# A change to a kernel

A Trainium2 kernel in Tile for eight cores. Each change is traced through the code before it is run; then its result is given, and at the end why.

## The inputs

From the reference program:

~~~python
kernel_name = 'mk_audio_tower_d1_tok_audfeat1024_r4_b59509'
~~~

The reference program's inputs, by name, type and shape, before any split over the cores:

~~~text
x: bfloat16 [64, 1, 750]
L0_tok_w1: bfloat16 [32, 1, 15]
L0_tok_b1: bfloat16 [32]
L0_tok_w2: bfloat16 [64, 32, 7]
L0_tok_b2: bfloat16 [64]
L0_tok_w3: bfloat16 [256, 64, 9]
L0_tok_b3: bfloat16 [256]
L0_tok_w4: bfloat16 [256, 8, 3]
L0_tok_b4: bfloat16 [256]
L0_tok_w5: bfloat16 [256, 256, 1]
L0_tok_b5: bfloat16 [256]
L0_tok_rope_freqs: bfloat16 [8]
L0_tok_norm_w: bfloat16 [256]
L0_attn_w_qkv: bfloat16 [256, 3072]
L0_attn_w_out: bfloat16 [1024, 256]
L0_attn_b_out: bfloat16 [256]
L0_attn_ln_gamma: bfloat16 [256]
L0_attn_ln_beta: bfloat16 [256]
L0_ffn_Wg: bfloat16 [256, 8]
L0_ffn_W1: bfloat16 [8, 256, 512]
L0_ffn_W2: bfloat16 [8, 512, 256]
~~~

## The kernel

This version passes the check below.

~~~python
import numpy as np
import ml_dtypes
import concourse.bass as bass
import concourse.tile as tile
from concourse import mybir
BF = mybir.dt.bfloat16
F32 = mybir.dt.float32
ACT = mybir.ActivationFunctionType
ALU = mybir.AluOpType
AX = mybir.AxisListType
CORES = ("core_a", "core_b", "hbm")
def input_shard_spec():
    return {"x": (CORES, None, None)}
def _consts():
    p = np.arange(128)
    gmask = ((p[:, None] % 32) // 8 == np.arange(32)[None, :] // 8).astype(np.float32)
    pswap = np.zeros((128, 128), np.float32)
    pswap[p, p ^ 1] = 1.0
    ma = np.zeros((128, 4, 32), np.float32)
    mb = np.zeros((128, 4, 20), np.float32)
    for b in range(4):
        for r in range(20):
            if r % 4 == b:
                ma[b, :, r] = 1.0
            else:
                mb[b, :, r] = -1.0e9
    oh = np.zeros((128, 8), np.float32)
    oh[p, (p % 16) // 2] = 1.0
    iota = np.tile(np.arange(8, dtype=np.float32), (128, 1))
    sgn = np.where(p % 2 == 0, 1.0, -1.0).astype(np.float32)[:, None]
    cols = [gmask, oh, iota, sgn, sgn], [pswap, ma.reshape(128, 128), mb.reshape(128, 80)]
    return [np.ascontiguousarray(np.concatenate(c, 1)).astype(ml_dtypes.bfloat16) for c in cols]
def kernel(tc, ins, outs):
    ET = mybir.EngineType
    with tc.manual_schedule(engines={ET.SP, ET.Activation, ET.DVE, ET.PE, ET.Pool}):
        _body(tc, ins, outs)
def _body(tc, ins, outs):
    nc = tc.nc
    V, S, G, T = nc.vector, nc.scalar, nc.gpsimd, nc.tensor
    out = outs[0]
    c1_d, c2_d = (nc.inline_tensor(c, name=f"c{i}_d") for i, c in enumerate(_consts()))
    def dap(name, offset, ap):
        return bass.AP(tensor=ins[name][:].tensor, offset=offset, ap=ap)
    def bc(ap, axis, n):
        a = [list(v) for v in ap.ap]
        a.insert(axis, [0, n])
        return bass.AP(tensor=ap.tensor, offset=ap.offset, ap=a)
    def bcol(ap):
        return bass.AP(tensor=ap.tensor, offset=ap.offset, ap=[list(ap.ap[0]), [0, 128]])
    with tc.sbuf_pool(name="sb", bufs=1) as sb:
        pools = []
        def push(name):
            pools.append(tc.psum_pool(name=name, bufs=1))
            pools.append(pools[-1].__enter__())
        def pop():
            pools.pop()
            pools.pop().__exit__(None, None, None)
        def t_(shape, dt, name):
            return sb.tile(shape, dt, name=name)
        def pt(name, dt=F32, bufs=4):
            return pools[-1].tile([128, 512 if dt == F32 else 1024], dt, name=name, tag="p", bufs=bufs)
        def pa(name, dt=F32, pool=1):
            return pools[pool].tile([128, 4, 512 if dt == F32 else 1024], dt, name=name, tag="A", bufs=1)
        def p8(name, dt=F32):
            return pt(name, dt, 8)
        fl = lambda x: x[:].rearrange("p a b -> p (a b)")
        f2 = lambda x: x.rearrange("p m n -> p (m n)")
        frow = t_([128, 8], BF, "frow")
        xs = t_([8, 840], BF, "xs")
        w1p = t_([32, 64], BF, "w1p")
        w2n = t_([64, 32, 7], BF, "w2n")
        w3n = t_([128, 2, 64, 9], BF, "w3n")
        w3r = t_([128, 9, 64], BF, "w3r")
        w3T = [t_([128, 4, 128], BF, f"w3T{m}") for m in range(2)]
        w3l = [t_([128, 128], BF, f"w3l{m}") for m in range(2)]
        w4n = t_([128, 2, 8, 3], BF, "w4n")
        w5n = t_([128, 2, 256], BF, "w5n")
        c1 = t_([128, 50], BF, "c1")
        c2 = t_([128, 336], BF, "c2")
        brow1 = t_([128, 128], BF, "brow1")
        brow2 = t_([128, 128], BF, "brow2")
        brow = t_([128, 1024], BF, "brow")
        nwp = t_([128, 2], BF, "nwp")
        gb = t_([128, 2, 2], BF, "gb")
        wg = t_([128, 2, 8], BF, "wg")
        wout = t_([128, 8, 256], BF, "wout")
        wqk = t_([128, 2, 2048], BF, "wqk")
        wvv = t_([128, 2, 1024], BF, "wvv")
        w1s = t_([128, 8, 2, 512], BF, "w1s")
        w2s = t_([128, 8, 4, 256], BF, "w2s")
        pswap, maskA, maskB = c2[:, 0:128], c2[:, 128:256], c2[:, 256:336]
        gmask, onehot, iota8, sgn = c1[:, 0:32], c1[:, 32:40], c1[0:40, 40:48], c1[:, 48:49]
        It = t_([128, 128], BF, "It")
        I = It[:]
        bmt = t_([128, 200], BF, "bmt")
        bm = bmt[:]
        onesA = t_([128, 128], BF, "onesA")
        onesB = t_([128, 128], BF, "onesB")
        onesN = t_([128, 128], BF, "onesN")
        one1 = t_([128, 32], BF, "one1")
        h2s = t_([128, 30, 8], BF, "h2s")
        h3p = t_([128, 2, 2, 7, 4], BF, "h3p")
        n1T = t_([128, 2, 2, 32], BF, "n1T")
        E = t_([128, 2, 8, 32], BF, "E")
        w2c = t_([128, 256], BF, "w2c")
        browc = t_([128, 256], BF, "browc")
        eps = t_([128, 4], F32, "eps")
        tc_ = t_([128, 2, 5, 8], F32, "tc_")
        S.preload_act_table_set("trig_and_small")
        ld = nc.sync.dma_start
        def vec_ld(q, out_, nm_):
            q(out=out_, in_=dap(nm_, 0, [[1, 128], [128, 2]]))
        def brow_ld(q, i, nm_):
            q(out=brow[0:1, 256 * i:256 + 256 * i], in_=dap(nm_, 0, [[0, 1], [1, 256]]))
        gd = G.dma_start
        gd(out=w2n[:], in_=ins["L0_tok_w2"][:, :, :])
        V.memset(w1p[:], 0.0)
        V.memset(xs[:, 0:32], 0.0)
        V.memset(xs[:, 780:840], 0.0)
        gd(out=w1p[:, 24:39], in_=ins["L0_tok_w1"][:, 0, :])
        ld(out=frow[:], in_=dap("L0_tok_rope_freqs", 0, [[0, 128], [1, 8]]))
        ld(out=xs[:, 31:781], in_=ins["x"][:, 0, :])
        V.memset(It[:], 1.0)
        V.memset(brow1[:], 0.0)
        G.affine_select(out=It[:], in_=It[:], pattern=[[-1, 128]], compare_op=ALU.is_equal, fill=0.0, base=0, channel_multiplier=1)
        V.memset(brow1[32:33, 0:96], -1.0e4)
        V.memset(brow1[64:65, 32:128], -1.0e4)
        V.memset(brow2[:], 0.0)
        gd(out=brow2[0:1, :].rearrange("o (r c) -> o r c", r=2), in_=dap("L0_tok_b2", 0, [[0, 1], [0, 2], [1, 64]]))
        for m in range(2):
            ld(out=w3n[:, m], in_=ins["L0_tok_w3"][128 * m:128 * m + 128, :, :])
        ld(out=brow1[0:1, :].rearrange("o (r c) -> o r c", r=4), in_=dap("L0_tok_b1", 0, [[0, 1], [0, 4], [1, 32]]))
        wq = ins["L0_attn_w_qkv"]
        ld(out=wqk[:, 0, 0:1024], in_=wq[0:128, 0:1024])
        ld(out=c1[:], in_=c1_d[:, :])
        ld(out=w4n[:], in_=ins["L0_tok_w4"][:, :, :].rearrange("(m p) c t -> p m c t", p=128))
        ld(out=wqk[:, 0, 1024:2048], in_=wq[0:128, 1024:2048])
        ld(out=w5n[:], in_=ins["L0_tok_w5"][:, :, 0].rearrange("(m p) c -> p m c", p=128))
        ld(out=c2[:], in_=c2_d[:, :])
        ld(out=wqk[:, 1], in_=wq[128:256, 0:2048])
        V.memset(brow[:], 0.0)
        vec_ld(gd, nwp[:], "L0_tok_norm_w")
        for i, nm_ in enumerate(("L0_tok_b3", "L0_tok_b4", "L0_tok_b5")):
            brow_ld(gd, i, nm_)
        for i, nm_ in enumerate(("L0_attn_ln_gamma", "L0_attn_ln_beta")):
            vec_ld(ld, gb[:, i, :], nm_)
        brow_ld(ld, 3, "L0_attn_b_out")
        ld(out=wg[:], in_=ins["L0_ffn_Wg"][:, :].rearrange("(k p) e -> p k e", p=128))
        ld(out=wout[:], in_=ins["L0_attn_w_out"][:, :].rearrange("(c p) n -> p c n", p=128))
        ld(out=wvv[:], in_=wq[:, 2048:3072].rearrange("(k p) n -> p k n", p=128))
        for i in range(4):
            ld(out=w1s[:, 2 * i:2 * i + 2], in_=ins["L0_ffn_W1"][2 * i:2 * i + 2, :, :].rearrange("e (k p) n -> p e k n", p=128))
        for i, n in ((0, 2), (2, 2), (4, 2), (6, 1), (7, 1)):
            ld(out=w2s[:, i:i + n], in_=ins["L0_ffn_W2"][i:i + n, :, :].rearrange("e (k p) n -> p e k n", p=128))
        for k in range(2):
            for t in range(5):
                V.memset(tc_[:, k, t, :], float(t / (2 * np.pi * (k + 1))))
        zt = t_([128, 80], F32, "zt")
        zr = t_([128, 80], F32, "zr")
        sn = t_([128, 10, 8], F32, "sn")
        V.tensor_tensor(out=zt[:].rearrange("p (a f) -> p a f", f=8), in0=tc_[:].rearrange("p k t f -> p (k t) f"), in1=bc(frow[:], 1, 10), op=ALU.mult)
        V.memset(bm, 0.0)
        V.tensor_scalar(out=zr[:], in0=zt[:], scalar1=12582912.0, scalar2=-12582912.0, op0=ALU.add, op1=ALU.add)
        V.memset(w2c[:], 0.0)
        V.tensor_tensor(out=zr[:], in0=zt[:], in1=zr[:], op=ALU.subtract)
        V.memset(bmt[0:1, :], 1.0)
        V.memset(bmt[32:33, 0:8], 1.0)
        V.memset(bmt[64:65, 192:200], 1.0)
        V.memset(h2s[:], 0.0)
        for m in range(2):
            V.memset(w3l[m][:], 0.0)
        S.activation(out=sn[:].rearrange("p a f -> p (a f)"), in_=zr[:], func=ACT.Sin, scale=6.283185)
        S.preload_act_table_set("gelu_and_others")
        push("ps0")
        w3p = w3n[:].rearrange("p m c t -> p m t c")
        w2p = w2n[:].rearrange("m c t -> m t c")
        w3f = w3r[:].rearrange("p t c -> p (t c)")
        pX = p8("pX", BF)
        for g in range(25):
            T.transpose(pX[0:39, 8 * g:8 * g + 8], xs[:, 32 * g:32 * g + 39], I[0:8, 0:8])
        xT = t_([128, 200], BF, "xT")
        V.memset(xT[:], 0.0)
        w1T = t_([128, 128], BF, "w1T")
        V.memset(w1T[:], 0.0)
        V.tensor_copy(out=xT[0:39, :], in_=pX[0:39, 0:200])
        pW = p8("pW", BF)
        for j in range(4):
            T.transpose(pW[0:39, 32 * j:32 * j + 32], w1p[:, 24 - 8 * j:63 - 8 * j], I[0:32, 0:32])
        V.tensor_copy(out=w1T[0:39, :], in_=pW[0:39, 0:128])
        G.tensor_copy(out=w3r[:], in_=w3p[:, 1])
        pB0 = p8("pB0", BF)
        def t0(a, k):
            T.transpose(pB0[64 * k:64 * k + 64, a * 128:a * 128 + 128], w3p[:, 0, 2 * a + k, :], I)
        p1 = p8("p1")
        pW2_ = p8("pW2_", BF)
        for k in range(7):
            o = 128 if k < 4 else 64
            T.transpose(pW2_[32 * (k % 4):32 * (k % 4) + 32, o:o + 64], w2p[:, k, :], I[0:64, 0:64])
        V.tensor_copy(out=w2c[:, 128:192], in_=pW2_[:, 128:192])
        V.tensor_copy(out=w2c[0:96, 64:128], in_=pW2_[0:96, 64:128])
        T.matmul(p1[:, 0:200], lhsT=brow1[:], rhs=bm, start=True, stop=False)
        T.matmul(p1[:, 0:200], lhsT=w1T[:], rhs=xT[:], start=False, stop=True)
        h1 = t_([128, 25, 8], BF, "h1")
        S.activation(out=fl(h1), in_=p1[:, 0:200], func=ACT.Gelu)
        def w3_out(m, pB, copy):
            copy(out=w3T[m][:].rearrange("p a n -> p (a n)"), in_=pB[:, 0:512])
            copy(out=w3l[m][0:64, :], in_=pB[0:64, 512:640])
        for a in range(4):
            for k in range(2):
                t0(a, k)
        T.transpose(pB0[0:64, 512:640], w3p[:, 0, 8, :], I)
        p2 = p8("p2")
        T.matmul(p2[:, 0:184], lhsT=brow2[:], rhs=bm[:, 0:184], start=True, stop=False)
        for i, o in enumerate((128, 64, 0)):
            T.matmul(p2[:, 0:184], lhsT=w2c[:, o:o + 128], rhs=h1[:, i:i + 23, :].rearrange("p u b -> p (u b)"), start=False, stop=i == 2)
        w3_out(0, pB0, S.copy)
        S.activation(out=h2s[:, 4:27, :].rearrange("p u b -> p (u b)"), in_=p2[:, 0:184], func=ACT.Gelu)
        cf = t_([128, 10, 8], F32, "cf")
        cs = t_([128, 10], F32, "cs")
        cq = t_([128, 5], F32, "cq")
        nwq = t_([128, 2], F32, "nwq")
        nwf = t_([128, 2], F32, "nwf")
        cA = t_([128, 2, 2, 5, 4], BF, "cA")
        sB = t_([128, 2, 2, 5, 4], BF, "sB")
        pB1 = p8("pB1", BF)
        for a in range(4):
            T.transpose(pB1[:, a * 128:a * 128 + 128], w3f[:, 128 * a:128 * a + 128], I)
        T.transpose(pB1[0:64, 512:640], w3f[:, 512:576], I)
        V.memset(h3p[:], 0.0)
        w4b = t_([128, 2, 3, 32], BF, "w4b")
        w4c = t_([128, 6, 32], BF, "w4c")
        w4T = t_([128, 6, 128], BF, "w4T")
        V.memset(w4T[:], 0.0)
        for m in range(2):
            V.tensor_tensor(
                out=w4b[:, m].rearrange("p t (g i) -> p t g i", i=8), in0=bc(w4n[:, m].rearrange("p c t -> p t c"), 2, 4),
                in1=bc(gmask.rearrange("p (g i) -> p g i", i=8), 1, 3), op=ALU.mult)
        V.tensor_tensor(out=cf[:], in0=sn[:], in1=bc(onehot, 1, 10), op=ALU.mult)
        V.transpose(w4c[:].rearrange("p a n -> p (a n)"), w4b[:].rearrange("p m t n -> p (m t n)"))
        for q in range(4):
            V.tensor_copy(out=w4T[32 * q:32 * q + 32, :, 32 * q:32 * q + 32], in_=w4c[32 * q:32 * q + 32, :, :])
        w3_out(1, pB1, V.tensor_copy)
        V.tensor_reduce(out=cs[:], in_=cf[:], axis=AX.X, op=ALU.add)
        w5T = t_([128, 2, 256], BF, "w5T")
        pB3 = p8("pB3", BF)
        for k in range(2):
            for m in range(2):
                T.transpose(pB3[:, k * 256 + m * 128:k * 256 + m * 128 + 128], w5n[:, m, 128 * k:128 * k + 128], I)
        pN = p8("pN")
        T.matmul(pN[:, 0:2], lhsT=pswap, rhs=nwp[:], start=True, stop=True)
        S.copy(out=fl(w5T), in_=pB3[:, 0:512])
        p3 = p8("p3")
        h2v = h2s[:].rearrange("p q (h b) -> p q h b", h=2)
        for m in range(2):
            T.matmul(p3[:, 40 * m:40 * m + 40], lhsT=brow[:, 128 * m:128 + 128 * m], rhs=bm[:, 0:40], start=True, stop=False)
            o = p3[:, 40 * m:40 * m + 40].rearrange("p (h v b) -> p h v b", h=2, v=5)
            for a in range(4):
                r = h2v[:, 2 * a:2 * a + 21:5, :, :].rearrange("p q h b -> p h q b")
                T.matmul(o, lhsT=w3T[m][:, a, :], rhs=r, start=False, stop=False)
            r = h2v[:, 8:29:5, :, :].rearrange("p q h b -> p h q b")
            T.matmul(o, lhsT=w3l[m][:], rhs=r, start=False, stop=True)
        h3f = h3p[:].rearrange("p m h v b -> p m h (v b)")
        S.activation(out=h3f[:, :, :, 4:24], in_=p3[:, 0:80].rearrange("p (m h n) -> p m h n", m=2, h=2), func=ACT.Gelu)
        ex4 = lambda a: bc(bc(a, 2, 4), 1, 2)
        V.scalar_tensor_tensor(out=cq[:], in0=cs[:, 5:10], scalar=-2.0, in1=cs[:, 5:10], op0=ALU.mult, op1=ALU.mult)
        V.tensor_scalar(out=nwf[:], in0=nwp[:], scalar1=1.0, scalar2=None, op0=ALU.mult)
        V.tensor_scalar(out=cq[:], in0=cq[:], scalar1=1.0, scalar2=None, op0=ALU.add)
        V.tensor_scalar(out=nwq[:], in0=pN[:, 0:2], scalar1=sgn, scalar2=None, op0=ALU.mult)
        for m in range(2):
            V.tensor_scalar(out=cA[:, m], in0=ex4(cq[:]), scalar1=nwf[:, m:m + 1], scalar2=None, op0=ALU.mult)
        for m in range(2):
            V.tensor_scalar(out=sB[:, m], in0=ex4(cs[:, 0:5]), scalar1=nwq[:, m:m + 1], scalar2=None, op0=ALU.mult)
        cAf = cA[:].rearrange("p m h t b -> p (m h t b)")
        sBf = sB[:].rearrange("p m h t b -> p (m h t b)")
        G.memset(onesA[:], 1.0 / 256)
        G.memset(onesB[:], 1.0e-5 / 256)
        G.memset(onesN[:], -1.0 / 256)
        for i, v in enumerate((1.0e-13, 1.0e-8, 1.0e-6, 1.0e-5)):
            G.memset(eps[:, i:i + 1], v)
        G.memset(one1[:], 1.0)
        G.memset(browc[:], 0.0)
        p4 = p8("p4")
        for m in range(2):
            o = p4[:, 40 * m:40 * m + 40]
            T.matmul(o, lhsT=brow[:, 256 + 128 * m:384 + 128 * m], rhs=bm[:, 0:40], start=True, stop=False)
            for k in range(3):
                T.matmul(o.rearrange("p (h n) -> p h n", h=2), lhsT=w4T[:, 3 * m + k, :], rhs=h3f[:, m, :, 4 * k:4 * k + 20], start=False, stop=k == 2)
        h4 = t_([128, 2, 40], BF, "h4")
        S.activation(out=fl(h4), in_=p4[:, 0:80], func=ACT.Gelu)
        p5 = p8("p5")
        for m in range(2):
            o = p5[:, 40 * m:40 * m + 40]
            T.matmul(o, lhsT=brow[:, 512 + 128 * m:640 + 128 * m], rhs=bm[:, 0:40], start=True, stop=False)
            for k in range(2):
                T.matmul(o, lhsT=w5T[:, k, 128 * m:128 * m + 128], rhs=h4[:, k, :], start=False, stop=k == 1)
        h5 = t_([128, 2, 40], BF, "h5")
        S.activation(out=f2(h5[:]), in_=p5[:, 0:80], func=ACT.Gelu)
        S.preload_act_table_set("natural_log_exp_and_others")
        pop()
        push("psA")
        push("ps1")
        hA = t_([128, 2, 40], BF, "hA")
        hB = t_([128, 2, 40], BF, "hB")
        sq5 = t_([128, 2, 40], BF, "sq5")
        sqc = t_([128, 2, 40], BF, "sqc")
        cenb = t_([128, 2, 40], BF, "cenb")
        ms = t_([128, 8], F32, "ms")
        wbn = t_([128, 8], BF, "wbn")
        V.tensor_tensor(out=f2(hA[:]), in0=f2(h5[:]), in1=cAf, op=ALU.mult)
        V.tensor_tensor(out=f2(hB[:]), in0=f2(h5[:]), in1=sBf, op=ALU.mult)
        G.tensor_tensor(out=f2(sq5[:]), in0=f2(h5[:]), in1=f2(h5[:]), op=ALU.mult)
        pq = [pt("pq0"), pt("pq1")]
        pH = pt("pH")
        pS2 = pt("pS2")
        pS = pa("pS")[:, 0, :]
        cenp = pH[:, 0:80].rearrange("p (m n) -> p m n", m=2)
        hup = pS2[:, 120:200].rearrange("p (m n) -> p m n", m=2)
        for i, (st, hx) in enumerate(((I, hA), (pswap, hB))):
            T.matmul(cenp, lhsT=st, rhs=hx[:], start=i == 0, stop=False)
            for k in range(2):
                T.matmul(cenp, lhsT=onesN[:], rhs=bc(hx[:, k, :], 1, 2), start=False, stop=i == 1 and k == 1)
        V.memset(n1T[:], 0.0)
        V.memset(E[:].rearrange("p h a n -> p (h a n)"), 0.0)
        V.tensor_copy(out=f2(cenb[:]), in_=pH[:, 0:80])
        V.tensor_tensor(out=f2(sqc[:]), in0=f2(cenb[:]), in1=f2(cenb[:]), op=ALU.mult)
        for m in range(2):
            T.matmul(pS[:, 0:40], lhsT=onesB[:], rhs=sq5[:, m, :], start=m == 0, stop=False)
        def proj(b, cs_):
            for c in cs_:
                for w in range(2):
                    col = 1024 * w + 128 * (4 * b + c)
                    for k in range(2):
                        T.matmul(pq[b][:, (2 * c + w) * 40:(2 * c + w) * 40 + 40], lhsT=wqk[:, k, col:col + 128], rhs=cenb[:, k, :], start=k == 0, stop=k == 1)
        proj(0, range(2))
        for m in range(2):
            T.matmul(pS[:, 0:40], lhsT=onesA[:], rhs=sqc[:, m, :], start=False, stop=m == 1)
        proj(0, range(2, 4))
        proj(1, range(4))
        for m in range(2):
            T.matmul(pS2[:, 40:80], lhsT=onesA[:], rhs=sq5[:, m, :], start=m == 0, stop=m == 1)
        T.matmul(hup, lhsT=I, rhs=hA[:], start=True, stop=False)
        T.matmul(hup, lhsT=pswap, rhs=hB[:], start=False, stop=True)
        for m in range(2):
            T.matmul(pS2[:, 100:101], lhsT=onesA[:], rhs=gb[:, 1, m:m + 1], start=m == 0, stop=m == 1)
        g1 = t_([128, 40], F32, "g1")
        r1 = t_([128, 40], F32, "r1")
        S.activation(out=g1[:], in_=pS[:, 0:40], func=ACT.Ln, bias=eps[:, 0:1])
        S.activation(out=g1[:], in_=g1[:], func=ACT.Exp, scale=-0.5)
        S.activation(out=r1[:], in_=pS2[:, 40:80], func=ACT.Ln, bias=eps[:, 1:2])
        S.activation(out=r1[:], in_=r1[:], func=ACT.Exp, scale=-0.5)
        dg = t_([128, 2, 128], BF, "dg")
        gng = t_([128, 2], BF, "gng")
        mb_ = t_([1, 1], F32, "mb_")
        V.tensor_reduce(out=mb_[:], in_=brow[0:1, 768:1024], axis=AX.X, op=ALU.add)
        for m in range(2):
            V.tensor_scalar(out=dg[:, m, :], in0=I, scalar1=gb[:, 0, m:m + 1], scalar2=None, op0=ALU.mult)
        V.tensor_scalar(out=gng[:], in0=gb[:, 0, :], scalar1=-1.0 / 256, scalar2=None, op0=ALU.mult)
        qk = t_([128, 8, 2, 40], BF, "qk")
        for b in range(2):
            V.tensor_tensor(out=qk[:, 4 * b:4 * b + 4].rearrange("p c w n -> p (c w) n"), in0=pq[b][:, 0:320].rearrange("p (a n) -> p a n", n=40), in1=bc(g1[:], 1, 8), op=ALU.mult)
        V.tensor_scalar(out=mb_[:], in0=mb_[:], scalar1=-1.0 / 256, scalar2=None, op0=ALU.mult)
        S.activation(out=browc[0:1, :], in_=brow[0:1, 768:1024], func=ACT.Identity, bias=mb_[0:1, 0:1])
        V.tensor_tensor(out=n1T[:, :, :, 0:20], in0=cenb[:].rearrange("p m (h n) -> p m h n", h=2), in1=bc(g1[:].rearrange("p (h n) -> p h n", h=2), 1, 2), op=ALU.mult)
        btc = t_([128, 2], F32, "btc")
        hr = t_([128, 2, 40], F32, "hr")
        hcr = t_([128, 2, 40], F32, "hcr")
        hrb = t_([128, 2, 40], F32, "hrb")
        hrc = t_([128, 2, 40], F32, "hrc")
        wt = [wout[:]]
        for n in (128, 64, 32):
            nx = t_([128, 8, n], F32, f"wt{n}")
            G.tensor_tensor(out=nx[:], in0=wt[-1][:, :, 0:n], in1=wt[-1][:, :, n:2 * n], op=ALU.add)
            wt.append(nx[:])
        pS4 = pa("pS4")
        for j in range(4):
            T.matmul(pS4[:, j, 0:80], lhsT=maskA, rhs=maskB, start=True, stop=False, skip_group_check=True)
        for c in range(8):
            c2i, x = c // 2, c % 2
            for half in range(2):
                g = 2 * x + half
                for j in range(4):
                    T.matmul(
                        pS4[32 * g:32 * g + 20, j, 20 * c2i:20 * c2i + 20],
                        lhsT=qk[32 * j:32 * j + 32, c, 0, 20 * half:20 * half + 20],
                        rhs=qk[32 * j:32 * j + 32, c, 1, 20 * half:20 * half + 20],
                        start=False, stop=True, skip_group_check=True, tile_position=(32 * j, 32 * g),
                    )
        wv = wvv[:].rearrange("p k (c x n) -> p k c x n", c=4, x=2)
        pV = pt("pV")
        for x in range(2):
            for k in range(2):
                T.matmul(pV[64 * x:64 * x + 64, :], lhsT=n1T[:, k].rearrange("p h n -> p (h n)"), rhs=wv[:, k, :, x, :], start=k == 0, stop=k == 1)
        S4v = pS4[:, :, 0:80].rearrange("p j (c n) -> p j c n", c=4)
        mx = t_([128, 2, 4, 2], F32, "mx")
        sc = t_([128, 2, 8, 20], F32, "sc")
        PT = t_([128, 2, 8, 32], BF, "PT")
        vs = [t_([128, 256], BF, f"vs{hf}") for hf in range(2)]
        sh = lambda hf: S4v[:, :, 2 * hf:2 * hf + 2, :]
        for hf in range(2):
            V.tensor_reduce(out=mx[:, hf], in_=sh(hf), axis=AX.X, op=ALU.max)
        for hf in range(2):
            V.tensor_tensor(out=sc[:, hf].rearrange("p (j c) n -> p j c n", j=4), in0=sh(hf), in1=bc(mx[:, hf], 3, 20), op=ALU.subtract)
            S.activation(out=E[:, hf, :, 0:20], in_=sc[:, hf], func=ACT.Exp, scale=float(32 ** -0.5))
        for hf in range(2):
            S.copy(out=vs[hf][:], in_=pV[:, 256 * hf:256 * hf + 256])
        for hf in range(2):
            V.transpose(PT[:, hf].rearrange("p a n -> p (a n)"), E[:, hf].rearrange("p a n -> p (a n)"))
        V.tensor_tensor(out=hcr[:], in0=cenp, in1=bc(r1[:], 1, 2), op=ALU.mult)
        V.tensor_tensor(out=hr[:], in0=hup, in1=bc(r1[:], 1, 2), op=ALU.mult)
        V.tensor_tensor(out=btc[:], in0=gb[:, 1, :], in1=bc(pS2[:, 100:101], 1, 2)[:, :, 0], op=ALU.subtract)
        G.tensor_tensor(out=hrc[:], in0=hcr[:], in1=bc(btc[:], 2, 40), op=ALU.add)
        G.tensor_tensor(out=hrb[:], in0=hr[:], in1=bc(gb[:, 1, :], 2, 40), op=ALU.add)
        V.tensor_reduce(out=ms[:], in_=wt[-1], axis=AX.X, op=ALU.add)
        V.tensor_scalar(out=wbn[:], in0=ms[:], scalar1=-1.0 / 256, scalar2=None, op0=ALU.mult)
        pop()
        push("psB")
        pO = [pa("pO0"), pa("pO1", pool=3)]
        rec = [t_([128, 4, 40], F32, f"rec{hf}") for hf in range(2)]
        oT = [t_([128, 4, 40], BF, f"oT{hf}") for hf in range(2)]
        for hf in range(2):
            for j in range(4):
                for g in range(4):
                    T.matmul(
                        pO[hf][32 * j:32 * j + 32, g, 0:40].rearrange("p (c n) -> p c n", c=2),
                        lhsT=one1[32 * g:32 * g + 20, :], rhs=PT[32 * g:32 * g + 20, hf, 2 * j:2 * j + 2, 0:20],
                        start=True, stop=True, skip_group_check=True, tile_position=(32 * g, 32 * j),
                    )
            for j in range(4):
                for g in range(4):
                    for c in range(2):
                        T.matmul(
                            pO[hf][32 * j:32 * j + 32, g, 40 + 20 * c:60 + 20 * c],
                            lhsT=vs[hf][32 * g:32 * g + 20, 128 * c + 32 * j:128 * c + 32 * j + 32], rhs=PT[32 * g:32 * g + 20, hf, 2 * j + c, 0:20],
                            start=True, stop=True, skip_group_check=True, tile_position=(32 * g, 32 * j),
                        )
            S.activation(out=rec[hf][:], in_=pO[hf][:, :, 0:40], func=ACT.Ln)
        for hf in range(2):
            S.activation(out=rec[hf][:], in_=rec[hf][:], func=ACT.Exp, scale=-1.0)
            V.tensor_tensor(out=oT[hf][:], in0=pO[hf][:, :, 40:80], in1=rec[hf][:], op=ALU.mult)
        pW2 = pa("pW2")[:, 0, :]
        oTv = [o[:].rearrange("p (x h) (c n) -> p x h c n", x=2, c=2) for o in oT]
        aov = pW2[:, 0:80].rearrange("p (m n) -> p m n", m=2)
        for m in range(2):
            T.matmul(pW2[:, 40 * m:40 * m + 40], lhsT=browc[:, 128 * m:128 * m + 128], rhs=bm[:, 0:40], start=m == 0, stop=False, skip_group_check=True)
        for c in range(8):
            r = oTv[c // 4][:, c % 2, :, (c // 2) % 2, :]
            T.matmul(pW2[:, 0:80].rearrange("p (m h n) -> p m h n", m=2, h=2), lhsT=bcol(wbn[:, c:c + 1]), rhs=bc(r, 1, 2), start=False, stop=False, skip_group_check=True)
            for m in range(2):
                o = pW2[:, 40 * m:40 * m + 40]
                T.matmul(o.rearrange("p (h n) -> p h n", h=2), lhsT=wout[:, c, 128 * m:128 * m + 128], rhs=r, start=False, stop=c == 7, skip_group_check=True)
        sqa = t_([128, 2, 40], BF, "sqa")
        aob = t_([128, 2, 40], BF, "aob")
        S.activation(out=f2(sqa[:]), in_=pW2[:, 0:80], func=ACT.Square)
        V.tensor_copy(out=f2(aob[:]), in_=pW2[:, 0:80])
        pop()
        push("ps2")
        pT_ = pt("pT_")
        pT2 = pt("pT2")
        for m in range(2):
            T.matmul(pT_[:, 0:40], lhsT=onesA[:], rhs=sqa[:, m, :], start=m == 0, stop=m == 1)
        t1c = pT2[:, 0:80].rearrange("p (m n) -> p m n", m=2)
        for m in range(2):
            T.matmul(t1c, lhsT=bcol(gng[:, m:m + 1]), rhs=bc(aob[:, m, :], 1, 2), start=m == 0, stop=False, skip_group_check=True)
        for m in range(2):
            T.matmul(t1c[:, m, :], lhsT=dg[:, m, :], rhs=aob[:, m, :], start=False, stop=True, skip_group_check=True)
        g2 = t_([128, 40], F32, "g2")
        S.activation(out=g2[:], in_=pT_[:, 0:40], func=ACT.Ln, bias=eps[:, 2:3])
        S.activation(out=g2[:], in_=g2[:], func=ACT.Exp, scale=-0.5)
        t1 = t_([128, 2, 40], F32, "t1")
        V.tensor_tensor(out=t1[:], in0=aov, in1=bc(gb[:, 0, :], 2, 40), op=ALU.mult)
        h2c = t_([128, 2, 40], F32, "h2c")
        n2 = t_([128, 2, 40], BF, "n2")
        V.tensor_tensor(out=h2c[:], in0=t1c, in1=bc(g2[:], 1, 2), op=ALU.mult)
        V.tensor_tensor(out=f2(n2[:]), in0=f2(h2c[:]), in1=f2(hrc[:]), op=ALU.add)
        sq2 = t_([128, 2, 40], BF, "sq2")
        S.activation(out=f2(sq2[:]), in_=f2(n2[:]), func=ACT.Square)
        h2r = t_([128, 2, 40], F32, "h2r")
        h2b = t_([128, 2, 40], BF, "h2b")
        G.tensor_tensor(out=h2r[:], in0=t1[:], in1=bc(g2[:], 1, 2), op=ALU.mult)
        for m in range(2):
            perm = lambda x: x.rearrange("p (h t b) -> p h t b", h=2, t=5)
            G.tensor_tensor(out=h2b[:, m, :].rearrange("p (h b t) -> p h t b", h=2, b=4), in0=perm(h2r[:, m, :]), in1=perm(hrb[:, m, :]), op=ALU.add)
        pR = pt("pR")
        for k in range(2):
            T.matmul(pR[0:40, 0:8], lhsT=n2[:, k, :], rhs=wg[:, k, :], start=k == 0, stop=k == 1)
        pE, pY = [], []
        cbs = t_([128, 8, 40], BF, "cbs")
        hE = [t_([128, 2, 4, 40], BF, f"hE{b}") for b in range(4)]
        hQ = [t_([128, 2, 4, 40], BF, f"hQ{b}") for b in range(4)]
        z = [t_([128, 2, 2, 40], BF, f"z{b}") for b in range(4)]
        hbt = lambda x: x.rearrange("p (h t b) -> p h b t", h=2, t=5)
        flat = lambda x: x[:].rearrange("p e c n -> p (e c n)")
        def w1_mm(b):
            pE.append(pt(f"pE{b}"))
            for ei in range(2):
                for hc in range(4):
                    o = pE[b][:, 160 * ei + 40 * hc:160 * ei + 40 * hc + 40].rearrange("p (h b t) -> p h b t", h=2, b=4)
                    for k in range(2):
                        T.matmul(o, lhsT=w1s[:, 2 * b + ei, k, 128 * hc:128 * hc + 128], rhs=hbt(n2[:, k, :]), start=k == 0, stop=k == 1)
        def relu(b):
            S.activation(out=flat(hE[b]), in_=pE[b][:, 0:320], func=ACT.Relu)
        def sq(b):
            V.tensor_tensor(out=flat(hQ[b]), in0=flat(hE[b]), in1=flat(hE[b]), op=ALU.mult)
        def w2_mm(b, eis=(0, 1)):
            pY.append(pt(f"pY{len(pY)}"))
            for ei in eis:
                for m in range(2):
                    for hc in range(4):
                        T.matmul(pY[-1][:, 80 * ei + 40 * m:80 * ei + 40 * m + 40], lhsT=w2s[:, 2 * b + ei, hc, 128 * m:128 * m + 128], rhs=hQ[b][:, ei, hc, :], start=hc == 0, stop=hc == 3)
        lg = t_([40, 8], F32, "lg")
        m8 = t_([40, 8], F32, "m8")
        nm = t_([40, 1], F32, "nm")
        i8 = t_([40, 8], mybir.dt.uint32, "i8")
        i8f = t_([40, 2], F32, "i8f")
        ex = t_([40, 8], F32, "ex")
        zs = t_([40, 4], F32, "zs")
        em = t_([40, 8], F32, "em")
        cb = t_([40, 8], BF, "cb")
        g3 = t_([40, 3], F32, "g3")
        w1_mm(0)
        pU = pt("pU")
        for m in range(2):
            T.matmul(pU[0:40, 0:1], lhsT=sq2[:, m, :], rhs=onesA[:, 0:1], start=m == 0, stop=m == 1)
        w1_mm(1)
        S.activation(out=g3[:, 0:1], in_=pU[0:40, 0:1], func=ACT.Ln, bias=eps[0:40, 3:4])
        S.activation(out=g3[:, 1:2], in_=g3[:, 0:1], func=ACT.Exp, scale=-0.5)
        relu(0)
        V.tensor_copy(out=lg[:], in_=pR[0:40, 0:8])
        V.max(out=m8[:], in_=lg[:])
        V.max_index(out=i8[:], in_max=m8[:], in_values=lg[:])
        V.tensor_copy(out=i8f[:], in_=i8[:, 0:2])
        V.tensor_scalar(out=em[:], in0=iota8, scalar1=i8f[:, 0:1], scalar2=None, op0=ALU.is_equal)
        V.tensor_scalar(out=nm[:], in0=m8[:, 0:1], scalar1=-1.0, scalar2=g3[:, 1:2], op0=ALU.mult, op1=ALU.mult)
        S.activation(out=ex[:], in_=lg[:], func=ACT.Exp, scale=g3[:, 1:2], bias=nm[:, 0:1], accum_out=zs[:, 0:1])
        V.scalar_tensor_tensor(out=em[:], in0=iota8, scalar=i8f[:, 1:2], in1=em[:], op0=ALU.is_equal, op1=ALU.max)
        sq(0)
        w1_mm(2)
        w1_mm(3)
        relu(1)
        S.activation(out=g3[:, 2:3], in_=g3[:, 0:1], func=ACT.Exp, scale=-1.0)
        relu(2)
        relu(3)
        V.scalar_tensor_tensor(out=em[:], in0=em[:], scalar=1.0, in1=ex[:], op0=ALU.mult, op1=ALU.mult, accum_out=zs[:, 1:2])
        V.scalar_tensor_tensor(out=zs[:, 2:3], in0=zs[:, 0:1], scalar=1.0e-8, in1=zs[:, 1:2], op0=ALU.mult, op1=ALU.add)
        V.reciprocal(out=zs[:, 3:4], in_=zs[:, 2:3])
        sq(1)
        V.tensor_scalar(out=cb[:], in0=em[:], scalar1=zs[:, 3:4], scalar2=g3[:, 2:3], op0=ALU.mult, op1=ALU.mult)
        sq(2)
        sq(3)
        w2_mm(0)
        w2_mm(1)
        pC = pa("pC")[:, 0, :]
        for e in range(8):
            T.matmul(pC[:, 40 * e:40 * e + 40].rearrange("p (h b t) -> p h b t", h=2, b=4), lhsT=bcol(cb[:, e:e + 1]), rhs=hbt(I[0:40, 0:40]), start=True, stop=True)
        S.copy(out=cbs[:].rearrange("p e n -> p (e n)"), in_=pC[:, 0:320])
        w2_mm(2)
        w2_mm(3, (0,))
        w2_mm(3, (1,))
        for b in range(4):
            if b == 3:
                break
            V.tensor_tensor(out=z[b][:], in0=pY[b][:, 0:160].rearrange("p (e m n) -> p e m n", e=2, m=2), in1=bc(cbs[:, 2 * b:2 * b + 2, :], 2, 2), op=ALU.mult)
        for ei in range(2):
            V.tensor_tensor(out=z[3][:, ei], in0=pY[3 + ei][:, 80 * ei:80 * ei + 80].rearrange("p (m n) -> p m n", m=2), in1=bc(cbs[:, 6 + ei, :], 1, 2), op=ALU.mult)
        pF = [pt("pF0"), pt("pF1")]
        mine = t_([40, 256], BF, "mine")
        for m in range(2):
            T.matmul(pF[m][0:40, 0:128], lhsT=h2b[:, m, :], rhs=I, start=True, stop=False)
        for e in range(8):
            for m in range(2):
                T.matmul(pF[m][0:40, 0:128], lhsT=z[e // 2][:, e % 2, m, :], rhs=I, start=False, stop=e == 7)
        S.copy(out=mine[:, 0:128], in_=pF[0][0:40, 0:128])
        V.tensor_copy(out=mine[:, 128:256], in_=pF[1][0:40, 0:128])
        every = t_([40, 8, 256], BF, "every")
        with tc.collective(replica_groups=[list(range(8))], shared_outs=[every[:]], sems=1) as cc:
            (recv,) = cc.sems
            cc.remote_dma_broadcast_einops(every[:], mine[:], remote_sem=recv, repeat="R p f -> S p R f")
            cc.wait_inc(recv, 16, acquire=[every[:]])
        ov = out[:, :, :].rearrange("(r b) t f -> (b t) r f", r=8)
        nc.sync.dma_start(out=ov, in_=every[:])
        pop()
        pop()
~~~

## The check

Each version is built for the chip and then run in the instruction-level simulator with its race detector on. The run must end, and the outputs must be finite and agree with the reference within bounds. A version can fail by a data race, a semaphore race, a deadlock, NaN or inf, wrong values, a read of memory that it has not written, or a refusal by the build. The simulator fills memory that was never written with NaN and refuses most reads of bytes that still belong to an earlier tile. Tile gives a tile its slot at its first write; tiles of one tag take their slots in the order in which the code first writes them, while other ready work may be reordered; a deadlock over slots is found when the kernel is built.

## Change 1, to the kernel above

~~~diff
--- before.py
+++ after.py
@@ -13,23 +13,11 @@
     return {"x": (CORES, None, None)}
 def _consts():
     p = np.arange(128)
-    gmask = ((p[:, None] % 32) // 8 == np.arange(32)[None, :] // 8).astype(np.float32)
-    pswap = np.zeros((128, 128), np.float32)
-    pswap[p, p ^ 1] = 1.0
-    ma = np.zeros((128, 4, 32), np.float32)
-    mb = np.zeros((128, 4, 20), np.float32)
-    for b in range(4):
-        for r in range(20):
-            if r % 4 == b:
-                ma[b, :, r] = 1.0
-            else:
-                mb[b, :, r] = -1.0e9
-    oh = np.zeros((128, 8), np.float32)
-    oh[p, (p % 16) // 2] = 1.0
-    iota = np.tile(np.arange(8, dtype=np.float32), (128, 1))
-    sgn = np.where(p % 2 == 0, 1.0, -1.0).astype(np.float32)[:, None]
-    cols = [gmask, oh, iota, sgn, sgn], [pswap, ma.reshape(128, 128), mb.reshape(128, 80)]
-    return [np.ascontiguousarray(np.concatenate(c, 1)).astype(ml_dtypes.bfloat16) for c in cols]
+    gmask = (p[:, None] % 32) // 8 == np.arange(32)[None, :] // 8
+    onehot = (p[:, None] % 16) // 2 == np.arange(8)[None, :]
+    iota = np.tile(np.arange(8), (128, 1))
+    sgn = np.tile(np.where(p % 2 == 0, 1, -1)[:, None], (1, 2))
+    return np.concatenate([gmask, onehot, iota, sgn], 1).astype(ml_dtypes.bfloat16)
 def kernel(tc, ins, outs):
     ET = mybir.EngineType
     with tc.manual_schedule(engines={ET.SP, ET.Activation, ET.DVE, ET.PE, ET.Pool}):
@@ -38,7 +26,7 @@
     nc = tc.nc
     V, S, G, T = nc.vector, nc.scalar, nc.gpsimd, nc.tensor
     out = outs[0]
-    c1_d, c2_d = (nc.inline_tensor(c, name=f"c{i}_d") for i, c in enumerate(_consts()))
+    c1_d = nc.inline_tensor(_consts(), name="c1_d")
     def dap(name, offset, ap):
         return bass.AP(tensor=ins[name][:].tensor, offset=offset, ap=ap)
     def bc(ap, axis, n):
@@ -76,7 +64,9 @@
         w4n = t_([128, 2, 8, 3], BF, "w4n")
         w5n = t_([128, 2, 256], BF, "w5n")
         c1 = t_([128, 50], BF, "c1")
-        c2 = t_([128, 336], BF, "c2")
+        pswap_t = t_([128, 128], BF, "pswap_t")
+        masks = t_([128, 208], BF, "masks")
+        vr = t_([128, 128], BF, "vr")
         brow1 = t_([128, 128], BF, "brow1")
         brow2 = t_([128, 128], BF, "brow2")
         brow = t_([128, 1024], BF, "brow")
@@ -88,7 +78,7 @@
         wvv = t_([128, 2, 1024], BF, "wvv")
         w1s = t_([128, 8, 2, 512], BF, "w1s")
         w2s = t_([128, 8, 4, 256], BF, "w2s")
-        pswap, maskA, maskB = c2[:, 0:128], c2[:, 128:256], c2[:, 256:336]
+        pswap, maskA, maskB = pswap_t[:], masks[:, 0:128], masks[:, 128:208]
         gmask, onehot, iota8, sgn = c1[:, 0:32], c1[:, 32:40], c1[0:40, 40:48], c1[:, 48:49]
         It = t_([128, 128], BF, "It")
         I = It[:]
@@ -108,8 +98,8 @@
         tc_ = t_([128, 2, 5, 8], F32, "tc_")
         S.preload_act_table_set("trig_and_small")
         ld = nc.sync.dma_start
-        def vec_ld(q, out_, nm_):
-            q(out=out_, in_=dap(nm_, 0, [[1, 128], [128, 2]]))
+        def vec_ld(q, i, nm_):
+            q(out=vr[2 * i:2 * i + 2, :], in_=dap(nm_, 0, [[128, 2], [1, 128]]))
         def brow_ld(q, i, nm_):
             q(out=brow[0:1, 256 * i:256 + 256 * i], in_=dap(nm_, 0, [[0, 1], [1, 256]]))
         gd = G.dma_start
@@ -126,6 +116,7 @@
         V.memset(brow1[32:33, 0:96], -1.0e4)
         V.memset(brow1[64:65, 32:128], -1.0e4)
         V.memset(brow2[:], 0.0)
+        V.memset(vr[:], 0.0)
         gd(out=brow2[0:1, :].rearrange("o (r c) -> o r c", r=2), in_=dap("L0_tok_b2", 0, [[0, 1], [0, 2], [1, 64]]))
         for m in range(2):
             ld(out=w3n[:, m], in_=ins["L0_tok_w3"][128 * m:128 * m + 128, :, :])
@@ -136,14 +127,13 @@
         ld(out=w4n[:], in_=ins["L0_tok_w4"][:, :, :].rearrange("(m p) c t -> p m c t", p=128))
         ld(out=wqk[:, 0, 1024:2048], in_=wq[0:128, 1024:2048])
         ld(out=w5n[:], in_=ins["L0_tok_w5"][:, :, 0].rearrange("(m p) c -> p m c", p=128))
-        ld(out=c2[:], in_=c2_d[:, :])
         ld(out=wqk[:, 1], in_=wq[128:256, 0:2048])
         V.memset(brow[:], 0.0)
-        vec_ld(gd, nwp[:], "L0_tok_norm_w")
+        vec_ld(gd, 0, "L0_tok_norm_w")
         for i, nm_ in enumerate(("L0_tok_b3", "L0_tok_b4", "L0_tok_b5")):
             brow_ld(gd, i, nm_)
         for i, nm_ in enumerate(("L0_attn_ln_gamma", "L0_attn_ln_beta")):
-            vec_ld(ld, gb[:, i, :], nm_)
+            vec_ld(ld, 1 + i, nm_)
         brow_ld(ld, 3, "L0_attn_b_out")
         ld(out=wg[:], in_=ins["L0_ffn_Wg"][:, :].rearrange("(k p) e -> p k e", p=128))
         ld(out=wout[:], in_=ins["L0_attn_w_out"][:, :].rearrange("(c p) n -> p c n", p=128))
@@ -247,7 +237,11 @@
             for m in range(2):
                 T.transpose(pB3[:, k * 256 + m * 128:k * 256 + m * 128 + 128], w5n[:, m, 128 * k:128 * k + 128], I)
         pN = p8("pN")
-        T.matmul(pN[:, 0:2], lhsT=pswap, rhs=nwp[:], start=True, stop=True)
+        T.matmul(pN[:, 0:2], lhsT=vr[:], rhs=I[:, 0:2], start=True, stop=True)
+        V.tensor_copy(out=nwf[:], in_=pN[:, 0:2])
+        V.tensor_copy(out=nwp[:], in_=nwf[:])
+        pN2 = p8("pN2")
+        T.matmul(pN2[:, 0:2], lhsT=pswap, rhs=nwp[:], start=True, stop=True)
         S.copy(out=fl(w5T), in_=pB3[:, 0:512])
         p3 = p8("p3")
         h2v = h2s[:].rearrange("p q (h b) -> p q h b", h=2)
@@ -263,15 +257,20 @@
         S.activation(out=h3f[:, :, :, 4:24], in_=p3[:, 0:80].rearrange("p (m h n) -> p m h n", m=2, h=2), func=ACT.Gelu)
         ex4 = lambda a: bc(bc(a, 2, 4), 1, 2)
         V.scalar_tensor_tensor(out=cq[:], in0=cs[:, 5:10], scalar=-2.0, in1=cs[:, 5:10], op0=ALU.mult, op1=ALU.mult)
-        V.tensor_scalar(out=nwf[:], in0=nwp[:], scalar1=1.0, scalar2=None, op0=ALU.mult)
         V.tensor_scalar(out=cq[:], in0=cq[:], scalar1=1.0, scalar2=None, op0=ALU.add)
-        V.tensor_scalar(out=nwq[:], in0=pN[:, 0:2], scalar1=sgn, scalar2=None, op0=ALU.mult)
+        V.tensor_scalar(out=nwq[:], in0=pN2[:, 0:2], scalar1=sgn, scalar2=None, op0=ALU.mult)
         for m in range(2):
             V.tensor_scalar(out=cA[:, m], in0=ex4(cq[:]), scalar1=nwf[:, m:m + 1], scalar2=None, op0=ALU.mult)
         for m in range(2):
             V.tensor_scalar(out=sB[:, m], in0=ex4(cs[:, 0:5]), scalar1=nwq[:, m:m + 1], scalar2=None, op0=ALU.mult)
         cAf = cA[:].rearrange("p m h t b -> p (m h t b)")
         sBf = sB[:].rearrange("p m h t b -> p (m h t b)")
+        sw = lambda x: x.rearrange("p (n two) -> p n two", two=2)
+        for k in range(2):
+            G.tensor_copy(out=sw(pswap)[:, :, k], in_=sw(I)[:, :, 1 - k])
+        G.memset(masks[:], 0.0)
+        G.tensor_copy(out=masks[0:4, 0:128].rearrange("p (r b) -> p r b", b=4), in_=bc(I[0:4, 0:4], 1, 32))
+        G.tensor_scalar(out=masks[0:4, 128:208], in0=masks[0:4, 0:80], scalar1=-1.0, scalar2=1.0e9, op0=ALU.add, op1=ALU.mult)
         G.memset(onesA[:], 1.0 / 256)
         G.memset(onesB[:], 1.0e-5 / 256)
         G.memset(onesN[:], -1.0 / 256)
@@ -338,10 +337,9 @@
         proj(1, range(4))
         for m in range(2):
             T.matmul(pS2[:, 40:80], lhsT=onesA[:], rhs=sq5[:, m, :], start=m == 0, stop=m == 1)
+        T.matmul(pS2[:, 104:108], lhsT=vr[:], rhs=I[:, 2:6], start=True, stop=True)
         T.matmul(hup, lhsT=I, rhs=hA[:], start=True, stop=False)
         T.matmul(hup, lhsT=pswap, rhs=hB[:], start=False, stop=True)
-        for m in range(2):
-            T.matmul(pS2[:, 100:101], lhsT=onesA[:], rhs=gb[:, 1, m:m + 1], start=m == 0, stop=m == 1)
         g1 = t_([128, 40], F32, "g1")
         r1 = t_([128, 40], F32, "r1")
         S.activation(out=g1[:], in_=pS[:, 0:40], func=ACT.Ln, bias=eps[:, 0:1])
@@ -352,20 +350,19 @@
         gng = t_([128, 2], BF, "gng")
         mb_ = t_([1, 1], F32, "mb_")
         V.tensor_reduce(out=mb_[:], in_=brow[0:1, 768:1024], axis=AX.X, op=ALU.add)
-        for m in range(2):
-            V.tensor_scalar(out=dg[:, m, :], in0=I, scalar1=gb[:, 0, m:m + 1], scalar2=None, op0=ALU.mult)
-        V.tensor_scalar(out=gng[:], in0=gb[:, 0, :], scalar1=-1.0 / 256, scalar2=None, op0=ALU.mult)
         qk = t_([128, 8, 2, 40], BF, "qk")
         for b in range(2):
             V.tensor_tensor(out=qk[:, 4 * b:4 * b + 4].rearrange("p c w n -> p (c w) n"), in0=pq[b][:, 0:320].rearrange("p (a n) -> p a n", n=40), in1=bc(g1[:], 1, 8), op=ALU.mult)
         V.tensor_scalar(out=mb_[:], in0=mb_[:], scalar1=-1.0 / 256, scalar2=None, op0=ALU.mult)
         S.activation(out=browc[0:1, :], in_=brow[0:1, 768:1024], func=ACT.Identity, bias=mb_[0:1, 0:1])
+        V.tensor_copy(out=gb[:].rearrange("p a b -> p (a b)"), in_=pS2[:, 104:108])
         V.tensor_tensor(out=n1T[:, :, :, 0:20], in0=cenb[:].rearrange("p m (h n) -> p m h n", h=2), in1=bc(g1[:].rearrange("p (h n) -> p h n", h=2), 1, 2), op=ALU.mult)
         btc = t_([128, 2], F32, "btc")
         hr = t_([128, 2, 40], F32, "hr")
         hcr = t_([128, 2, 40], F32, "hcr")
         hrb = t_([128, 2, 40], F32, "hrb")
         hrc = t_([128, 2, 40], F32, "hrc")
+        V.tensor_tensor(out=hcr[:], in0=cenp, in1=bc(r1[:], 1, 2), op=ALU.mult)
         wt = [wout[:]]
         for n in (128, 64, 32):
             nx = t_([128, 8, n], F32, f"wt{n}")
@@ -391,6 +388,9 @@
             for k in range(2):
                 T.matmul(pV[64 * x:64 * x + 64, :], lhsT=n1T[:, k].rearrange("p h n -> p (h n)"), rhs=wv[:, k, :, x, :], start=k == 0, stop=k == 1)
         S4v = pS4[:, :, 0:80].rearrange("p j (c n) -> p j c n", c=4)
+        pBm = pt("pBm")
+        for m in range(2):
+            T.matmul(pBm[:, 0:1], lhsT=onesA[:], rhs=gb[:, 1, m:m + 1], start=m == 0, stop=m == 1)
         mx = t_([128, 2, 4, 2], F32, "mx")
         sc = t_([128, 2, 8, 20], F32, "sc")
         PT = t_([128, 2, 8, 32], BF, "PT")
@@ -403,13 +403,15 @@
             S.activation(out=E[:, hf, :, 0:20], in_=sc[:, hf], func=ACT.Exp, scale=float(32 ** -0.5))
         for hf in range(2):
             S.copy(out=vs[hf][:], in_=pV[:, 256 * hf:256 * hf + 256])
+        V.tensor_tensor(out=hr[:], in0=hup, in1=bc(r1[:], 1, 2), op=ALU.mult)
+        V.tensor_tensor(out=btc[:], in0=gb[:, 1, :], in1=bc(pBm[:, 0:1], 1, 2)[:, :, 0], op=ALU.subtract)
         for hf in range(2):
             V.transpose(PT[:, hf].rearrange("p a n -> p (a n)"), E[:, hf].rearrange("p a n -> p (a n)"))
-        V.tensor_tensor(out=hcr[:], in0=cenp, in1=bc(r1[:], 1, 2), op=ALU.mult)
-        V.tensor_tensor(out=hr[:], in0=hup, in1=bc(r1[:], 1, 2), op=ALU.mult)
-        V.tensor_tensor(out=btc[:], in0=gb[:, 1, :], in1=bc(pS2[:, 100:101], 1, 2)[:, :, 0], op=ALU.subtract)
         G.tensor_tensor(out=hrc[:], in0=hcr[:], in1=bc(btc[:], 2, 40), op=ALU.add)
         G.tensor_tensor(out=hrb[:], in0=hr[:], in1=bc(gb[:, 1, :], 2, 40), op=ALU.add)
+        for m in range(2):
+            V.tensor_scalar(out=dg[:, m, :], in0=I, scalar1=gb[:, 0, m:m + 1], scalar2=None, op0=ALU.mult)
+        V.tensor_scalar(out=gng[:], in0=gb[:, 0, :], scalar1=-1.0 / 256, scalar2=None, op0=ALU.mult)
         V.tensor_reduce(out=ms[:], in_=wt[-1], axis=AX.X, op=ALU.add)
         V.tensor_scalar(out=wbn[:], in0=ms[:], scalar1=-1.0 / 256, scalar2=None, op0=ALU.mult)
         pop()
~~~

### Trace

1. Hunks in the order of the diff.
   - `_consts` returns one [128, 50] array; the block with `pswap`, `ma` and `mb` is gone.
   - A single `c1_d` inline tensor replaces the pair.
   - Tile `c2` [128, 336] is replaced by `pswap_t` [128, 128], `masks` [128, 208] and `vr` [128, 128].
   - `pswap, maskA, maskB` are renamed onto `pswap_t` and `masks`.
   - `vec_ld` now writes rows 2i and 2i+1 of `vr`; a memset of `vr` is added; the DMA into `c2` is removed.
   - `pN` becomes a transposing matmul of `vr`; copies into `nwf` and `nwp` follow; a new PSUM tile `pN2` (tag "p") takes the swap matmul.
   - The old `nwf` line goes; `nwq` reads `pN2`; Pool lines build `pswap` and `masks`.
   - `pS2[:, 104:108]` receives the gamma/beta matmul; the mean of beta leaves `pS2[:, 100:101]`.
   - `dg` and `gng` move later; a copy into `gb` is added; `hcr` moves earlier.
   - `pBm` (tag "p" of ps1) takes the mean of beta; `hr` and `btc` move ahead of the `PT` transposes.

2. Constants. The widths are 32 + 8 + 8 + 2 = 50, matching `c1`. `onehot` is true where (p % 16)//2 equals the column, as `oh` was. Concatenating bool with int gives integers, and 0 to 7 and ±1 are exact in bf16. Only `sgn` = `c1[:, 48:49]` is read of the last two columns. This closes.

3. `vr` layout. For i = 0, `[[128, 2], [1, 128]]` puts w[0:128] in row 0 and w[128:256] in row 1. For i = 1, gamma fills rows 2 and 3; for i = 2, beta fills rows 4 and 5. `V.memset(vr[:], 0.0)` stands before all three loads, so rows 6 to 127 are zero. `lhsT=vr[:], rhs=I[:, 0:2]` gives out[m, j] = vr[j, m], hence pN[p, m] = w[128m + p], as the old `nwp` held. Columns 2:6 give gamma 0, gamma 1, beta 0, beta 1, the flat order of `gb` [128, 2, 2]. The values passed through are bf16 times 1.0, so they stay exact.

4. Are `nwf` and `nwp` written before use? `V.tensor_copy(out=nwf[:], in_=pN[:, 0:2])` and `V.tensor_copy(out=nwp[:], in_=nwf[:])` precede the `pN2` matmul, and `nwf` is made earlier, beside `cf`. VectorE reads PSUM and writes SBUF, which is legal. The moving operand of `pN2` is sound.

5. The stationary operand of `pN2` is `pswap`. Who writes those bytes? `pswap` is `pswap_t[:]`. The removed line `ld(out=c2[:], in_=c2_d[:, :])` was the writer that stood ahead of the matmul; no load replaces it. The only writer now is:
   `for k in range(2): G.tensor_copy(out=sw(pswap)[:, :, k], in_=sw(I)[:, :, 1 - k])`.
   That loop stands after `sBf = ...`. The reader `T.matmul(pN2[:, 0:2], lhsT=pswap, rhs=nwp[:], start=True, stop=True)` stands before `S.copy(out=fl(w5T), ...)`, well above it.

6. Could the Pool copies nevertheless come first? Dependencies are derived from the order in which accesses are traced: the matmul is traced while `pswap_t` has no write, so no read-after-write edge can lead to it. The later Pool copies get a write-after-read edge, which makes them wait for the matmul. Every legal schedule therefore puts the read ahead of the write. No memset of `pswap_t` exists either, whereas `vr` and `masks` have theirs. The tile has not received its slot at that point, since the slot comes at the first write. The matmul thus reads 128 × 128 bf16 values that nobody wrote. Were it allowed to proceed on the fill, NaN would enter `pN2`, then `nwq`, `sB` and `hB`.

7. Contents of the late `pswap`: column 2n + k takes I's column 2n + 1 - k, so it is 1 where p = column ^ 1, as before. The later readers (`cenp` and `hup`) come after the Pool writes, so only `pN2` is hit.

8. Masks. `masks[0:4, 0:128]` holds 1 where column % 4 = p. The old `ma` left rows 20 to 31 of each group of 32 at zero; they are now set, giving 0 or -1e9 scores there. Does it matter? Those rows become columns 20 to 31 of `PT`, and the `pO` matmuls read only `0:20`. Each such row has a maximum of 0, so exp stays finite. `masks[0:4, 128:208]` is (x - 1)·1e9, so 0 or -1e9, with period 4 dividing 20, as in `mb`. Pool touches only SBUF, and each of the chained accesses stays on the first Q7 core's partitions for rows 0 to 3. This closes.

9. `pS2`. The start at columns 104:108 comes after the 40:80 group has stopped. The Trainium skill's PSUM page says `first_mm` clears the bits of the whole bank and leaves the data, so 40:80 survives. `hup` at 120:200 starts next and closes its own group; no group is open across another's start, and 108 is below 120. `gb` is copied out by VectorE.

10. Slots. ps0 has eight "p" banks; `pN2` is the tenth tile and reuses the second bank, `pW`'s, whose reader is the early `w1T` copy. In ps1 the sequence is `pq0, pq1, pH, pS2, pV, pBm`; `pV` reuses `pq0` and `pBm` reuses `pq1`, both freed by the `qk` multiplies. The `gb` copy follows those on VectorE and needs the earlier `pS2` matmuls. There is no cycle.

11. Moved readers. `hcr` needs `pH` and `r1`, both produced above it; `hr` and `btc` need `hup`, `r1`, `gb` and `pBm`, all earlier. `dg` and `gng` are first used in the `t1c` matmuls, far below. They close. SBUF growth is 128 + 208 + 128 - 336 = 128 bf16 columns, 256 bytes, which is small.

12. Weighing. One fault stands: the `pN2` matmul reads `pswap_t` before any instruction writes it, on every schedule. NaN would be its consequence, and an unallocated read might be reported at build, but the unwritten read is itself what is met first. The forecast is a read of never-written memory.

Verdict before the run: it reads memory that it has not written, or goes out of bounds (chance of passing: 3 in 100).

### Result

The version read memory that it had not written, or went out of bounds.

~~~text
concourse.bass_interp.WorkerFailure: Worker process crashed during simulation: 1 (exit code 1), 2 (exit code 1), 3 (exit code 1), 4 (exit code 1), 5 (exit code 1), 6 (exit code 1), 7 (exit code 1), 8 (exit code 1)
Worker 1 raised RuntimeError: Attempt to read data for sbuf tensor pswap_t_112 (id: 19) accessed memory that's uninitialized
(The other workers' errors are in this exception's `raised`, and on stderr.)
~~~

## Trying a fix

Steps 5 and 6 found this fault. The message's `pswap_t_112` (id 19) is `pswap_t`, read as `lhsT=pswap` by the `pN2` matmul; Worker 1 raised it, and all eight workers stopped. The Pool copies must be traced before that matmul, so they go straight after the `w3r` copy, with `I` already built.

~~~diff
--- before.py
+++ after.py
@@ -179,4 +179,7 @@
         V.tensor_copy(out=w1T[0:39, :], in_=pW[0:39, 0:128])
         G.tensor_copy(out=w3r[:], in_=w3p[:, 1])
+        sw = lambda x: x.rearrange("p (n two) -> p n two", two=2)
+        for k in range(2):
+            G.tensor_copy(out=sw(pswap)[:, :, k], in_=sw(I)[:, :, 1 - k])
         pB0 = p8("pB0", BF)
         def t0(a, k):
@@ -266,7 +269,4 @@
         cAf = cA[:].rearrange("p m h t b -> p (m h t b)")
         sBf = sB[:].rearrange("p m h t b -> p (m h t b)")
-        sw = lambda x: x.rearrange("p (n two) -> p n two", two=2)
-        for k in range(2):
-            G.tensor_copy(out=sw(pswap)[:, :, k], in_=sw(I)[:, :, 1 - k])
         G.memset(masks[:], 0.0)
         G.tensor_copy(out=masks[0:4, 0:128].rearrange("p (r b) -> p r b", b=4), in_=bc(I[0:4, 0:4], 1, 32))
~~~

The two copies write the even and the odd columns, 64 each, so all 128 columns of `pswap_t` are written before `pN2` reads them. They need only `It`, and no Pool instruction ahead of them waits for `pN2`, so no cycle arises. No tile is added. `masks`, `vr`, `nwp` and `gb` also have writers ahead of their readers. The remaining risk is a second fault in the parts the first run never reached, chiefly the masks or `pBm`. Chance of passing: 91 in 100.

The patched version passed the check.

The pass confirms the cause: once both copies are traced ahead of the `pN2` matmul, the unwritten read is gone, and no second fault shows in the masks or `pBm`. The patch cures the fault and keeps the on-chip constants. It adds no ordering beyond the write that the matmul needs. Its two hunks were run only together, and the patched version was not run on a chip.

## Why change 1 failed

The deciding rule is that bytes must be written before they are read; it comes from the check. Tile takes its dependencies from the traced order, so a reader traced ahead of its writer has nothing to wait for.

In the starting kernel `ld(out=c2[:], in_=c2_d[:, :])` stood ahead of the matmul and protected it.

A chip would be harmed too: by the code, the matmul would use leftover SBUF bytes, spoiling `nwq`, `sB` and `hB` (not run).

The trace in hindsight. Step 5 decided it by finding the removed `c2` load and the late Pool copies, and step 6 showed that no legal schedule could put the copies first. Step 10 is false in "the sequence is `pq0, pq1, pH, pS2, pV, pBm`": slots go by first write, and the `cenp` matmuls write `pH` before `proj(0, range(2))` writes `pq0`, so the order is `pH, pq0, pq1, pS2, pV, pBm`. Its statement that `pV` takes `pq0`'s slot and `pBm` takes `pq1`'s is therefore a guess. Its finding of no cycle is borne out by the patched version, which built and passed. The first run settles step 12's doubt: the build went through, and the simulator reported the read.

To carry over. When the writer of a tile is moved or replaced, as when a loaded constant becomes one computed on chip, list every reader of the tile and check that the bytes each one reads are written by lines ahead of it in the code; here Tile could not order a matmul after a write traced later.
